# A change to a kernel

A Trainium2 kernel in raw Bass. Each change is traced through the code before it is run; then its result is given, and at the end why.

## The inputs

From the reference program:

~~~python
kernel_name = 'mk_decoder_preln_d1_seqx_r8_05e152'
~~~

The reference program's inputs, by name, type and shape:

~~~text
x: float32 [32, 128, 128]
ctx_1024: float32 [32, 128, 128]
L0_attn_w_qkv: float32 [384, 128]
L0_attn_w_out: float32 [128, 128]
L0_xattn_Wq: float32 [128, 128]
L0_xattn_bq: float32 [128]
L0_xattn_Wk: float32 [128, 128]
L0_xattn_bk: float32 [128]
L0_xattn_Wv: float32 [128, 128]
L0_xattn_bv: float32 [128]
L0_xattn_Wo: float32 [128, 128]
L0_xattn_bo: float32 [128]
L0_ffn_gate_w: float32 [128, 8]
L0_ffn_w1: float32 [8, 128, 512]
L0_ffn_w2: float32 [8, 512, 128]
~~~

## The kernel

This version passes the check below. Parts that the changes do not touch are left out, as marked.

~~~python
import math
from itertools import zip_longest
import numpy as np
import concourse.bass as bass
from concourse import mybir
P = 128
B = 32
HEADS, HD = 16, 8
BLK = 32
NBLK = P // BLK
G = 4
NG = HEADS // G
WIN = 2 * BLK
CROSS_FROM = 16
CHUNKS = 2 * NG
VD = HD + 1
VROW = G * VD
HALF = NG // 2
SELF_WINDOW, CROSS_WINDOW = 32, 16
SCALE = 1.0 / math.sqrt(HD)
EPS = 1e-5
MASKED = -1e30
E, F, TOPK = 8, 512, 2
FC = F // P
TOKENS = B * P
CAP = TOKENS + P
# ... lines 27 to 34 stand in the diff
C_MASKS = C_SIN + P
C_HEAD = C_MASKS + 4 * WIN
C_BEFORE = C_HEAD + G
C_IOTA = C_BEFORE + P
C_ROWNO = C_IOTA + E
C_REGION = C_ROWNO + 1
C_UPTO = C_REGION + E
C_END = C_UPTO + E * E
BLOCK_ORDER = (0, 2, 1, 3)
SELF_ORDER = (np.arange(HEADS)[:, None, None] * HD + np.arange(HD // 2)[None, :, None] + np.arange(2)[None, None, :] * (HD // 2)).reshape(-1)
def shape_constants():
    c = np.zeros((P, C_END), np.float32)
    c[:, C_IDENT:C_IDENT + P] = np.eye(P)
# ... lines 48 to 54 left out
    for first in range(2):
        for q in range(BLK):
            for k in range(WIN):
                key, at = k - BLK, q
                if first and key < 0:
                    own, cross = False, 0 <= k - CROSS_FROM < min(at + 1, CROSS_WINDOW - 1 - at)
                else:
                    own = key <= at and at - key < SELF_WINDOW
                    cross = key <= at and at - key < CROSS_WINDOW and (not first or key - (at - CROSS_WINDOW + 1) <= at)
                for n, allowed in enumerate((own, cross)):
                    c[q::BLK, C_MASKS + (2 * n + first) * WIN + k] = 0.0 if allowed else MASKED
# ... lines 66 to 73 left out
def build(nc, x_in, ctxT_in, consts_in, wself_in, wcross_in, cols_in, rows_in, gate_in, w1_in, w2_in, out):
# ... lines 75 to 78 left out
    with ctx:
        def sb(name, shape, dt=F32):
            return ctx.enter_context(nc.sbuf_tensor(name, shape, dt))
# ... lines 82 to 86 left out
        results = nc.dram_tensor("expert_results", [TOPK * TOKENS, P], F32, kind="Internal").ap()
# ... lines 88 to 95 left out
        w1 = sb("w1", [P, E * F])
        w2 = sb("w2", [P, E * F])
# ... lines 98 to 104 left out
        eps = sb("eps", [P, 1])
# ... lines 106 to 116 left out
        k_heads = sb("k_heads", [P, G, BLK + P])
        shift = sb("shift", [P, HEADS], BF16)
        probs = sb("probs", [P, 2, 2, HEADS // 2, BLK])
# ... lines 120 to 126 left out
        p_scores = ctx.enter_context(nc.psum_tensor("p_scores", [P, HEADS, P], F32))
        p_probsT, p_qk, p_v_bank, p_att_bank = pb("p_probsT"), pb("p_qk"), pb("p_v_bank"), pb("p_att_bank")
        p_v, p_xT, p_x3T, p_bvo = [p_v_bank[:, i * P:(i + 1) * P] for i in range(4)]
        p_att, p_attT, p_proj = p_att_bank[:, 0:NG * VROW], p_att_bank[:, 160:160 + P], p_att_bank[:, 288:288 + P]
        p_logits, p_place = p_att_bank[:, 416:416 + 2 * E], p_att_bank[:, 432:432 + (2 * TOPK + 1) * E]
        p_total = p_place[:, 2 * TOPK * E:]
        row = sb("row", [P, 4, TOPK, ROW])
# ... lines 134 to 138 left out
        top_atf = sb("top_atf", [P, 2, TOPK])
        ratio = sb("ratio", [P, 2, 1])
        ratio1 = sb("ratio1", [P, 2, 1])
        onehot = sb("onehot", [P, 2 * TOPK + 1, E], BF16)
        begin = sb("begin", [P, E])
        place = sb("place", [P, 2 * TOPK, E])
        mine = sb("mine", [P, 2 * TOPK, E])
        slot_f = sb("slot_f", [P, 2 * TOPK])
        slot_u = sb("slot_u", [P, 4, TOPK], U32)
        result_no = sb("result_no", [P, 2, TOPK])
# ... lines 149 to 151 left out
        nblocks_i = sb("nblocks_i", [P, E], I32)
        nblocks = sb("nblocks", [P, E])
        summands = sb("summands", [P, E, E])
        ends = sb("ends", [P, E])
        early_ends = sb("early_ends", [P, E + 1])
        early_blocks = sb("early_blocks", [P, E])
        late_start = sb("late_start", [P, E + 1])
        late_room = sb("late_room", [P, E])
        late_row = sb("late_row", [P, 1])
        euler = sb("euler", [P, 1])
        gap = sb("gap", [P, 2])
        skip = sb("skip", [P, E])
# ... lines 164 to 171 stand in the diff
        gotT = sb("gotT", [P, 2, P])
        hidden = sb("hidden", [P, 2, F])
        weighted = sb("weighted", [P, U, P])
        result_at = sb("result_at", [P, U], U32)
        p_hidden = [p_scores[:, i * G:(i + 1) * G, :].rearrange("p g k -> p (g k)") for i in range(2)]
        p_gotT = [p_scores[:, i * G, :] for i in range(2, 4)]
        p_y = [p_qk[:, 0:P], p_probsT[:, 0:P]]
        CH = 4
        back = sb("back", [P, B // CH, CH, TOPK, P])
        s_x = [sem(f"x_loaded{i}") for i in range(2)]
        s_consts, s_wself, s_w = sem("constants_loaded"), sem("self_weights_loaded"), sem("weights_loaded")
        s_moe_w = sem("expert_weights_loaded")
# ... lines 184 to 189 left out
        s_qkraw, s_cos, s_rot, s_qk = sem("qk_in_psum"), sem("turned_by_cos"), sem("turned_by_sin"), sem("qk_made")
# ... lines 191 to 203 left out
        s_place, s_slot, s_begun = sem("placing_steps"), sem("slots_made"), sem("begin_moved")
        s_sent = [sem(f"rows_sent{i}") for i in range(4)]
        s_pads, s_padsent, s_table, s_tab = sem("pads_made"), sem("pads_sent"), sem("table_steps"), sem("table_made")
        s_block, s_blockT = sem("table_on_partitions"), sem("table_in_psum")
# ... lines 208 to 216 left out
        def cv(at, n):
            return consts[:, at:at + n]
        def x_of(n):
            return x[:, bass.ts(n, P)]
        ident = cv(C_IDENT, P)
        def natural(tile):
            return tile.rearrange("p (lo hi k) -> p hi lo k", lo=2, k=BLK)
# ... lines 224 to 249 left out
        def runs(h, c, lead):
            return not isinstance(h, int) or 0 <= c + lead < B
        def wait(eng, s, value):
            if not isinstance(value, int) or value > 0:
# ... lines 254 to 256 left out
        LEAD = 6
        def table_at(which, i):
            return block_tab[0:1, which, bass.ds(i, 1)]
        POOL_CHUNKS = (2, 5)
        DVE_CHUNKS = tuple(t for t in range(B // CH) if t not in POOL_CHUNKS)
        def add_results(eng, compute, chunks, s_added):
            for m, t in enumerate(chunks):
                part = x[:, t * CH * P:(t + 1) * CH * P].rearrange("p (b d) -> p b d", d=P)
                eng.wait_ge(s_read[t], 16)
                for k in range(TOPK):
                    if k:
                        eng.wait_ge(s_added, TOPK * m + k)
                    compute.tensor_tensor(part, part, back[:, t, :, k, :], ALU.add).then_inc(s_added, 1)
        def send_pads(eng, experts):
            eng.wait_ge(s_pads, 3)
            for e in experts:
                first = eng.value_load(region_end[0:1, e:e + 1], min_val=e * CAP, max_val=(e + 1) * CAP - P)
                eng.dma_start(sent[bass.ds(first, P), :], pad_row[:, :]).then_inc(s_padsent, 16)
        @block.sync
        def _(sp):
# ... lines 277 to 285 left out
            sp.dma_start(sent[E * CAP:E * CAP + P, :], pad_row[:, :]).then_inc(s_padsent, 16)
            PART = E * F // (B // 2)
# ... lines 288 to 299 left out
            sp.wait_ge(s_tab, 1)
            for t in range(4):
                sp.wait_ge(s_sent[t], 16 * TOPK * len(range(t, EARLY_TILES, 4)))
            for i in range(LEAD):
# ... lines 304 to 306 left out
            for slot in range(U):
                sp.wait_ge(s_back[slot], 16 * len(range(slot, BLOCKS, U)))
# ... lines 309 to 312 left out
            for t in range(B // CH):
                if t in POOL_CHUNKS:
                    sp.wait_ge(s_sum_pool, TOPK * (POOL_CHUNKS.index(t) + 1))
                else:
                    sp.wait_ge(s_sum, TOPK * (DVE_CHUNKS.index(t) + 1))
                sp.dma_start(ov[:, t * CH:(t + 1) * CH, :], xs[:, t * CH:(t + 1) * CH, :]).then_inc(s_out, 16)
            sp.wait_ge(s_out, 16 * (B // CH))
        def attention(kind):
            base = B * kind
            own = kind == 0
            ahead = 1 if own else 0
            low = 0 if own else CROSS_FROM
            w = wself if own else wcross
            wq, wk, wv, wo = (
                [wpaired[:, 0, :], wpaired[:, 1, :], w[:, 4 * P:5 * P], w[:, 5 * P:6 * P]] if own
                else [w[:, i * P:(i + 1) * P] for i in range(4)])
            def exists(h, c, lead):
                return not isinstance(h, int) or 0 <= base + c + lead < 2 * B
            def folds_bias(h, c):
                return not own and isinstance(h, int) and c == FIRST
            def pe_step(h, c):
                def at(lead):
# ... lines 335 to 337 left out
                def v_bank_read():
                    if isinstance(h, int) and base + c == B + FIRST + 1:
# ... lines 340 to 342 left out
                    if isinstance(h, int) and (runs(h, c, 3) if own else exists(h, c, 2)):
                        wait(nc.tensor, s_xT, count(2 + ahead) + 1)
                if runs(h, c, 1):
# ... lines 346 to 349 left out
                    mask_from = 0 if isinstance(h, int) and c == -1 else low
                    for r in range(NG):
                        for j in range(NBLK):
                            nc.tensor.matmul(p_scores[j * BLK:(j + 1) * BLK, r * G:(r + 1) * G, mask_from:WIN],
                                             ident_bf[r * BLK:(r + 1) * BLK, r * BLK:(r + 1) * BLK],
                                             masks_bf[r * BLK:(r + 1) * BLK, kind, int(j == 0), mask_from:].unsqueeze(1).to_broadcast([BLK, G, WIN - mask_from]),
                                             start=True, stop=False, skip_group_check=True)
                    for half in range(2):
                        for r in range(2 * half, 2 * half + 2):
                            for j in range(NBLK):
                                mm = nc.tensor.matmul(p_scores[j * BLK:(j + 1) * BLK, r * G:(r + 1) * G, low:WIN],
                                                      qk[r * BLK:(r + 1) * BLK, 0, j * BLK:(j + 1) * BLK],
                                                      k_heads[r * BLK:(r + 1) * BLK, :, j * BLK + low:j * BLK + WIN],
                                                      start=False, stop=False, skip_group_check=True)
                        mm.then_inc(s_scores, 1)
                yield
                if own and runs(h, c, 3):
                    n = count(3)
                    nc.tensor.wait_ge(s_xT, n + 1)
                    wait(nc.tensor, s_raw, n)
# ... lines 370 to 378 stand in the diff
                    if not runs(h, c, 1):
                        wait(nc.tensor, s_qk, n)
                    slot = (c + 2) % 2
                    nc.tensor.matmul(p_qk[:, 0:P], wq, xnT[:, slot, :], start=True, stop=True)
                    nc.tensor.wait_ge(s_ctx[slot], 8 * TURN * h + 16 * ((c + 2) // 2 + 1))
                    nc.tensor.matmul(p_qk[:, P:2 * P], wk, natural(ctxT[:, slot, :]), start=True, stop=True).then_inc(s_qkraw, 1)
                yield
                if runs(h, c, -1):
                    n = count(-1)
                    nc.tensor.wait_ge(s_att, n + 1)
                    nc.tensor.transpose(p_attT, att[:, :], ident).then_inc(s_aTraw, 1)
                yield
# ... lines 391 to 397 left out
                if runs(h, c, 1):
                    n = count(1)
                    for half in range(2):
                        nc.tensor.wait_ge(s_max, 2 * n + 1 + half)
                        for r in range(2 * half, 2 * half + 2):
                            mm = nc.tensor.matmul(p_scores[:, r * G:(r + 1) * G, low:WIN], minus_ident_bf[:, :],
                                                  shift[:, r * G:(r + 1) * G].unsqueeze(2).to_broadcast([P, G, WIN - low]),
                                                  start=False, stop=True, skip_group_check=True)
                        mm.then_inc(s_shifted, 1)
# ... lines 407 to 409 left out
                if not own:
# ... lines 411 to 419 left out
                if runs(h, c, 2):
                    v_bank_read()
                    src = xnT[:, (c + 2) % 2, :] if own else ctxT[:, (c + 2) % 2, :]
                    for b in range(NBLK):
                        pos = b if own else BLOCK_ORDER.index(b)
                        for g in range(G):
                            mm = nc.tensor.matmul(p_v[g * BLK:(g + 1) * BLK, b * BLK:(b + 1) * BLK],
                                                  src[:, pos * BLK:(pos + 1) * BLK], group_cols(wv, g), start=True, stop=True)
                    mm.then_inc(s_vraw, 1)
                if not own and runs(h, c, -2):
                    n = at(-2)
# ... lines 431 to 433 left out
                    nc.tensor.transpose(p_x3T, xn3[:, (c - 2) % 4, :], ident).then_inc(s_x3Traw, 1)
                if runs(h, c, 3 + ahead):
# ... lines 436 to 439 left out
                    nc.tensor.transpose(p_xT, xn[:, (c + 3 + ahead) % 2, :], ident).then_inc(s_xTraw, 1)
# ... lines 441 to 444 left out
                if runs(h, c, 0):
# ... lines 446 to 452 left out
                    if not own:
                        route_bank(nc.tensor, h, c)
                    for r in range(NG):
                        if r % HALF == 0:
                            nc.tensor.wait_ge(s_pT, 2 * n + 1 + r // HALF)
                        for ks in range(2):
                            for j in range(NBLK):
                                mm = nc.tensor.matmul(p_att[j * BLK:(j + 1) * BLK, r * VROW:(r + 1) * VROW],
                                                      probsT[:, 4 * (r // HALF) + 2 * ks + r % HALF, j * BLK:(j + 1) * BLK],
                                                      values[:, slot, j + ks, r, :, :],
                                                      start=(ks == 0), stop=(ks == 1), skip_group_check=True)
                    mm.then_inc(s_attraw, 1)
            def turn_probs(half):
                for i in range(CHUNKS // 2):
                    ks, r = i // 2, i % 2
                    mm = nc.tensor.transpose(p_probsT[:, i * P:(i + 1) * P],
                                             probs[:, half, ks, r * G:(r + 1) * G, :].rearrange("p g k -> p (g k)"), ident)
                return mm
            def act_step(h, c):
                def at(lead):
# ... lines 473 to 475 left out
                def v_bank_written():
                    if isinstance(h, int) and base + c == B + FIRST:
# ... lines 478 to 480 left out
                    if runs(h, c, 3 + ahead) or (own and c == B - 3):
                        lead = 3 + ahead if runs(h, c, 3 + ahead) else 3
                        wait(nc.scalar, s_xTraw, count(lead) + 1)
                    if not own and runs(h, c, -2):
                        nc.scalar.wait_ge(s_x3Traw, at(-2) + 1)
# ... lines 486 to 496 left out
                if own and runs(h, c, 3):
                    n = count(3)
                    nc.scalar.wait_ge(s_qkraw, n + 1)
                    wait(nc.scalar, s_qk, n - 1)
                    nc.scalar.copy(raw[:, (c + 3) % 2, :, :].rearrange("p t k -> p (t k)"), p_qk[:, 0:2 * P]).then_inc(s_raw, 1)
                if not own and runs(h, c, 2):
                    n = count(2)
                    nc.scalar.wait_ge(s_qkraw, n + 1)
                    nc.scalar.activation(qk[:, 1, :], p_qk[:, P:2 * P], ACT.Identity, bias=cols[:, 1:2])
                    nc.scalar.activation(qk[:, 0, :], p_qk[:, 0:P], ACT.Identity, bias=cols[:, 0:1]).then_inc(s_qk, 1)
# ... lines 507 to 527 left out
                if not own and runs(h, c, -2):
# ... lines 529 to 531 left out
                if runs(h, c, 2):
# ... lines 533 to 538 left out
                    for g in range(G):
                        lo = g * BLK
                        a = nc.scalar.copy(values[lo:lo + BLK, slot, 1:, :, g, 0:HD],
                                           p_v[lo:lo + BLK, :].rearrange("p (b r d) -> p b r d", b=NBLK, d=HD))
# ... lines 543 to 546 left out
                if own and isinstance(h, int) and c == -4:
                    first_values()
                if not own:
                    fill_rows(h, c)
                    ratio_act(h, c)
            def first_values():
                nc.scalar.wait_ge(s_rows_w, 16)
                nc.scalar.wait_ge(s_zero, 6)
                for g in range(G):
                    lo = g * BLK
                    nc.scalar.activation(values[lo:lo + BLK, :, 0, :, g, 0:HD],
                                         group_cols(rows[lo:lo + BLK, 0:P], g).unsqueeze(1).to_broadcast([BLK, 4, NG, HD]),
                                         ACT.Copy, scale=-1.0).then_inc(s_zero, 1)
            def pool_step(h, c):
                def count(lead):
                    return TURN * h + (c + lead + base)
                if folds_bias(h, c):
                    nc.gpsimd.wait_ge(s_bvo_sb, 1)
                    nc.gpsimd.tensor_tensor(rows[:, P:2 * P], rows[:, P:2 * P], bv_out[:, :], ALU.add).then_inc(s_bias, 1)
                    nc.gpsimd.wait_ge(s_bias, 1)
                if own and runs(h, c, 2):
                    n = count(2)
                    slot = (c + 2) % 2
                    wait(nc.gpsimd, s_qk, n)
                    nc.gpsimd.wait_ge(s_swap[slot], 16 * TURN * h + 32 * ((c + 2) // 2 + 1))
                    plain(nc.gpsimd)
                    nc.gpsimd.tensor_tensor(turned_sin[:, :, :], swapped[:, slot, :, :], cv(C_SIN, P).unsqueeze(1).to_broadcast([P, 2, P]), ALU.mult).then_inc(s_rot, 1)
                if runs(h, c, 2):
                    n = count(2)
                    nc.gpsimd.wait_ge(s_qk, n + 1)
                    wait(nc.gpsimd, s_scores, 2 * n)
                    nc.gpsimd.tensor_tensor(k_heads[:, :, BLK:], qk[:, 1:2, :].to_broadcast([P, G, P]),
                                            cv(C_HEAD, G).unsqueeze(2).to_broadcast([P, G, P]), ALU.mult).then_inc(s_spread, 1)
                if not own and (not isinstance(h, int) or c < B):
                    route_pool(h, c, [c - 6])
                yield
                if not own and runs(h, c, 4):
                    nc.gpsimd.wait_ge(s_xn, count(4) + 1)
                    nc.gpsimd.tensor_tensor(x_of(TURN * h + (c + 4)), x_of(TURN * h + (c + 4)), rows[:, P:2 * P], ALU.add).then_inc(s_bo, 1)
                yield
                if runs(h, c, 5 + ahead) or (not own and runs(h, c, -1)):
                    n = count(5 + ahead)
                    both = 1 if own else 2
# ... lines 590 to 592 left out
                    if not own and runs(h, c, -2):
                        nc.gpsimd.wait_ge(s_xn3, TURN * h + (c - 1))
                    nc.gpsimd.tensor_tensor(var_eps[:, 0:both], mean_var[:, 0:both, 1:2].squeeze(2),
                                            eps[:, 0:1].to_broadcast([P, both]), ALU.add).then_inc(s_ve, 1)
                    nc.gpsimd.wait_ge(s_ve, n + 1)
                    nc.gpsimd.tensor_tensor(rstd[:, 0:both], var_eps[:, 0:both], minus_half[:, 0:1].to_broadcast([P, both]), ALU.pow).then_inc(s_rstd, 1)
                if not own and isinstance(h, int) and c in LAST_SENDS:
                    route_pool(h, c, LAST_SENDS[c])
            def add_result(h, c):
                if runs(h, c, -1):
                    n = TURN * h + (c - 1 + base)
                    nc.vector.wait_ge(s_proj, n + 1)
                    if not own:
                        nc.vector.wait_ge(s_bo, n - base + 1)
                    nc.vector.tensor_tensor(x_of(TURN * h + (c - 1)), x_of(TURN * h + (c - 1)), p_proj, ALU.add).then_inc(s_res, 1)
            def normalise(h, c):
                norm_now, norm3_now = runs(h, c, 4 + ahead), not own and runs(h, c, -2)
                if norm_now or norm3_now:
                    n = TURN * h + (c + 4 + ahead + base)
                    nc.vector.wait_ge(s_rstd, n + 1)
                    if norm_now:
                        if not runs(h, c, 1):
                            wait(nc.vector, s_xTraw, n - 1)
                        nc.vector.tensor_scalar(xn[:, (c + ahead) % 2, :], x_of(TURN * h + (c + 4 + ahead)), mean_var[:, 0, 0:1], rstd[:, 0:1],
                                                    ALU.subtract, ALU.mult).then_inc(s_xn, 1)
                    if norm3_now:
                        wait(nc.vector, s_rows, TURN * h + (c - 5))
                        nc.vector.tensor_scalar(xn3[:, (c - 2) % 4, :], x_of(TURN * h + (c - 2)), mean_var[:, 1, 0:1], rstd[:, 1:2],
                                                    ALU.subtract, ALU.mult).then_inc(s_xn3, 1)
            def turn_qk(h, c):
# ... lines 623 to 626 left out
                nc.vector.tensor_tensor(turned_cos[:, :, :], raw[:, (c + 2) % 2, :, :], cv(C_COS, P).unsqueeze(1).to_broadcast([P, 2, P]), ALU.mult).then_inc(s_cos, 1)
# ... lines 628 to 630 left out
                nc.vector.tensor_tensor(qk[:, :, :], turned_cos[:, :, :], turned_sin[:, :, :], ALU.add).then_inc(s_qk, 1)
            def statistics(h, c):
                n = TURN * h + (c + 5 + ahead + base)
                if not (runs(h, c, 5 + ahead) or (not own and runs(h, c, -1))):
                    return
                if isinstance(h, int):
                    wait(nc.vector, s_rstd, n)
                if runs(h, c, 5 + ahead):
                    if own and isinstance(h, int) and c == -2:
                        nc.vector.wait_ge(s_x[1], 64)
                    if isinstance(h, int):
                        plain(nc.vector)
                    nc.vector.bn_stats(stats[:, 0, :], x_of(TURN * h + (c + 5 + ahead))).then_inc(s_stats, 1)
                if not own and runs(h, c, -1):
# ... lines 645 to 651 left out
                if not own and runs(h, c, -1):
# ... lines 653 to 656 left out
            def dve_step(h, c):
                def at(lead):
                    return TURN * h + (c + lead)
                def count(lead):
                    return TURN * h + (c + lead + base)
                if runs(h, c, 1):
                    n = count(1)
                    for half in range(2):
                        nc.vector.wait_ge(s_scores, 2 * n + 1 + half)
                        nc.vector.tensor_reduce(shift[:, half * 8:half * 8 + 8], p_scores[:, half * 8:half * 8 + 8, low:WIN],
                                                AX.X, ALU.max).then_inc(s_max, 1)
                yield
                if not own and isinstance(h, int) and c > B - 2:
# ... lines 670 to 678 stand in the diff
                    turn_qk(h, c)
                    add_result(h, c)
                    normalise(h, c)
                    yield
                    statistics(h, c)
                    yield
                else:
                    normalise(h, c)
                    add_result(h, c)
                    route_dve_bank(h, c)
                    route_dve(h, c)
                    if isinstance(h, int):
# ... lines 691 to 694 left out
                if runs(h, c, 0):
# ... lines 696 to 700 left out
                    nc.vector.tensor_tensor(att[:, :].rearrange("p (h d) -> p h d", d=HD), heads[:, :, 0:HD],
                                            inv_sum[:, :, :].to_broadcast([P, HEADS, HD]), ALU.mult).then_inc(s_att, 1)
            return pe_step, act_step, pool_step, dve_step
        def n_is_first(n):
            return isinstance(n, int) and n == 0
# ... lines 706 to 714 left out
        def route_pe(h, c):
            n = TURN * h + (c - 3)
            if runs(h, c, -3):
                nc.tensor.wait_ge(s_x3T, n + 1)
                if isinstance(h, int) and c > B:
# ... lines 720 to 727 left out
            if now:
                nc.tensor.wait_ge(s_onehot, pair + 1)
                mm = nc.tensor.matmul(p_place, before_bf[:, :], onehot[:, :, :].rearrange("p g e -> p (g e)"), start=True, stop=False,
                                      skip_group_check=True)
                for g in range(2 * TOPK):
                    mm = nc.tensor.matmul(p_place[:, (g + 1) * E:], ones_bf[:, :],
                                          onehot[:, g:g + 1, :].to_broadcast([P, 2 * TOPK - g, E]), start=False, stop=(g == 2 * TOPK - 1),
                                          skip_group_check=True)
                mm.then_inc(s_placed, 1)
# ... lines 737 to 749 left out
        def fill_rows(h, c):
            if runs(h, c, -4):
                n = TURN * h + (c - 4)
                t = c % 4
                if not isinstance(h, int) or c - 4 >= 4:
                    nc.scalar.wait_ge(s_sent[t], 32 * h + 32 * ((c - 4) // 4))
                nc.scalar.wait_ge(s_xn3, n + 1)
                nc.scalar.copy(row[:, t, :, 0:P], xn3[:, t:t + 1, :].to_broadcast([P, TOPK, P])).then_inc(s_rows, 1)
        def ratio_act(h, c):
            now, pair = choosing(h, c)
            if now and not (isinstance(h, int) and c >= B):
# ... lines 761 to 765 left out
        def ratio_pool(c):
            _, pair = choosing(0, c)
            nc.gpsimd.wait_ge(s_choose, CHOOSE_STEPS * pair + 3)
            nc.gpsimd.tensor_tensor(gap[:, :], top[:, :, 1:2].squeeze(2), top[:, :, 0:1].squeeze(2), ALU.subtract).then_inc(s_gap, 1)
            nc.gpsimd.wait_ge(s_gap, (c - B) // 2 + 1)
            nc.gpsimd.wait_ge(s_place, PLACE_STEPS * pair - PLACE_STEPS + 4)
            plain(nc.gpsimd)
            nc.gpsimd.tensor_tensor(ratio[:, :, :].squeeze(2), euler[:, 0:1].to_broadcast([P, 2]), gap[:, :], ALU.pow).then_inc(s_ratio, 1)
        def route_pool(h, c, tiles):
            for tile in tiles:
                if isinstance(h, int) and not 0 <= tile < B:
# ... lines 777 to 781 left out
                for k in range(TOPK):
                    nc.gpsimd.indirect_dma_start(out=sent, out_offset=bass.IndirectOffsetOnAxis(ap=slot_u[:, t, k:k + 1], axis=0),
                                                 in_=row[:, t, k, :], in_offset=None).then_inc(s_sent[t], 16)
        def route_dve_bank(h, c):
            V = nc.vector
            now, pair = choosing(h, c)
            if now:
                V.wait_ge(s_gate, 2 * pair + 2)
                V.tensor_copy(logits[:, :, :], p_logits.rearrange("p (t e) -> p t e", t=2)).then_inc(s_choose, 1)
            now, pair = placing(h, c)
            if now:
                V.wait_ge(s_placed, pair + 1)
                wait(V, s_begun, pair)
                V.tensor_tensor(place[:, :, :], begin[:, :].unsqueeze(1).to_broadcast([P, 2 * TOPK, E]),
                                p_place[:, 0:2 * TOPK * E].rearrange("p (g e) -> p g e", e=E), ALU.add).then_inc(s_place, 1)
                V.wait_ge(s_place, PLACE_STEPS * pair + 1)
                V.tensor_tensor(begin[:, :], begin[:, :], p_total, ALU.add).then_inc(s_begun, 1)
        def route_dve(h, c):
            V = nc.vector
            now, pair = choosing(h, c)
            if now:
# ... lines 803 to 816 left out
                done(V.tensor_copy(top_atf[:, :, :], top_at[:, :, 0:TOPK]))
                needs(6)
                wait(V, s_placed, pair)
                V.tensor_tensor(onehot[:, 0:2 * TOPK, :], cv(C_IOTA, E).unsqueeze(1).to_broadcast([P, 2 * TOPK, E]),
                                top_atf[:, :, :].rearrange("p t k -> p (t k)").unsqueeze(2).to_broadcast([P, 2 * TOPK, E]),
                                ALU.is_equal).then_inc(s_onehot, 1)
            now, pair = placing(h, c)
            if now:
# ... lines 825 to 829 left out
                done(V.tensor_scalar(ratio1[:, :, :], ratio[:, :, :], 1.0, None, ALU.add))
                half = slice((c - 5) % 4, (c - 5) % 4 + 2)
                if not isinstance(h, int) or c - 5 >= 4:
                    for t in range(half.start, half.stop):
                        V.wait_ge(s_sent[t], 32 * h + 32 * ((c - 5) // 4))
# ... lines 835 to 837 left out
                done(V.tensor_tensor(row[:, half, 1, P:P + 1], row[:, half, 0, P:P + 1], ratio[:, :, :], ALU.mult))
                needs(1)
                V.wait_ge(s_onehot, pair + 1)
                done(V.tensor_tensor(mine[:, :, :], place[:, :, :], onehot[:, 0:2 * TOPK, :], ALU.mult))
                done(V.tensor_copy(row[:, half, :, P + 1:P + 2].squeeze(3), result_no[:, :, :]))
                needs(5)
                done(V.tensor_reduce(slot_f[:, :], mine[:, :, :], AX.X, ALU.add))
                needs(6)
                done(V.tensor_scalar(result_no[:, :, :], result_no[:, :, :], float(2 * TOPK), None, ALU.add))
                needs(8)
                V.tensor_copy(slot_u[:, half, :].rearrange("p t k -> p (t k)"), slot_f[:, :]).then_inc(s_slot, 1)
        def step_of_table(op):
            op.then_inc(s_table, 1)
            table_steps[0] += 1
            nc.vector.wait_ge(s_table, table_steps[0])
        table_steps = [0]
        number = consts[:, C_ROWNO:C_ROWNO + 1]
        def blocks_of(first_rows, spare):
            V = nc.vector
            step_of_table(V.tensor_tensor(nblocks[:, :], begin[:, :], first_rows, ALU.subtract))
            step_of_table(V.tensor_scalar(count_i[:, :], nblocks[:, :], float(spare), None, ALU.add))
            step_of_table(V.tensor_scalar(nblocks_i[:, :], count_i[:, :], 7, None, ALU.arith_shift_right))
        def ends_of_blocks():
            V = nc.vector
            step_of_table(V.tensor_copy(nblocks[:, :], nblocks_i[:, :]))
            step_of_table(V.tensor_tensor(summands[:, :, :], cv(C_UPTO, E * E).rearrange("p (e b) -> p e b", b=E),
                                          nblocks[:, :].unsqueeze(1).to_broadcast([P, E, E]), ALU.mult))
            step_of_table(V.tensor_reduce(ends[:, :], summands[:, :, :], AX.X, ALU.add))
        def passed_blocks():
            V = nc.vector
# ... lines 868 to 893 stand in the diff
            step_of_table(V.tensor_tensor(early_blocks[:, :], early_ends[:, 1:E + 1], early_ends[:, 0:E], ALU.subtract))
            step_of_table(V.scalar_tensor_tensor(out=late_start[:, 0:E], in0=early_blocks[:, :], scalar=float(P), in1=cv(C_REGION, E), op0=ALU.mult, op1=ALU.add))
            step_of_table(V.tensor_tensor(late_room[:, :], late_start[:, 1:E + 1], late_start[:, 0:E], ALU.subtract))
            step_of_table(V.scalar_tensor_tensor(out=late_row[:, :], in0=number, scalar=float(P), in1=late_start[:, 0:1], op0=ALU.mult, op1=ALU.add))
        def late_blocks():
            V = nc.vector
            V.wait_ge(s_begun, B // 2)
            V.tensor_copy(region_end[:, :], begin[:, :]).then_inc(s_pads, 1)
            blocks_of(late_start[:, 0:E], P - 1)
            ends_of_blocks()
        def late_table():
            V = nc.vector
            step_of_table(V.scalar_tensor_tensor(out=skip[:, :], in0=nblocks[:, :], scalar=-float(P), in1=late_room[:, :], op0=ALU.mult, op1=ALU.add))
# ... lines 907 to 916 stand in the diff
            turns = (BLOCKS - LEAD - LOOP_BLOCKS_FROM) // U
            cols = {}
            for c in range(first, LOOP_BLOCKS_FROM):
                step(0, c, cols)
            with eng.Fori(0, turns) as h:
                cols = {}
                for c in range(LOOP_BLOCKS_FROM, LOOP_BLOCKS_FROM + U):
                    step(h, c, cols)
            cols = {}
            for c in range(LOOP_BLOCKS_FROM + U * turns, BLOCKS + 1):
                step(0, c, cols)
        def go(step, pieces):
# ... lines 929 to 931 left out
        def block_there(h, c, lead):
            return not isinstance(h, int) or 0 <= c + lead < BLOCKS
        def expert_pe(h, c, _):
            n = U * h + c
            if block_there(h, c, 0):
# ... lines 937 to 940 left out
                for f in range(FC):
                    mm = nc.tensor.matmul(p_hidden[half][:, f * P:(f + 1) * P], w1_now[:, half, f * P:(f + 1) * P], gotT[:, half, :],
                                          start=True, stop=True)
                mm.then_inc(s_up, 1)
            if block_there(h, c, -1):
# ... lines 946 to 949 left out
                for f in range(FC):
                    mm = nc.tensor.matmul(p_y[half], hidden[:, half, f * P:(f + 1) * P], w2_now[:, half, f * P:(f + 1) * P],
                                          start=(f == 0), stop=(f == FC - 1))
                mm.then_inc(s_down, 1)
            if block_there(h, c, 2):
                nc.tensor.wait_ge(s_got[(c + 2) % U], 16 * h + 16 * ((c + 2) // U + 1))
                wait(nc.tensor, s_gT, n + 1)
                nc.tensor.transpose(p_gotT[c % 2], got[:, (c + 2) % U, 0:P], ident).then_inc(s_gTraw, 1)
        def first_row(i):
            return nc.scalar.value_load(table_at(1, i), min_val=0, max_val=E * CAP)
        def read_rows(h, c, lead):
            slot = (c + lead) % U
            n = U * h + (c + lead)
            if not isinstance(h, int) or c + lead >= U:
                nc.scalar.wait_ge(s_y, n + 1 - U)
# ... lines 965 to 977 stand in the diff
                wait(nc.scalar, s_down, n - 1)
                nc.scalar.activation(hidden[:, half, :], p_hidden[half][:, :], ACT.Gelu).then_inc(s_gelu, 1)
# ... lines 980 to 985 stand in the diff
                if c + lead not in cols:
                    cols[c + lead] = nc.vector.value_load(table_at(0, n + lead), min_val=0, max_val=(E - 1) * F)
                return cols[c + lead]
            if block_there(h, c, 2):
                at = col(2)
                wait(nc.vector, s_up, n + 1)
                nc.vector.tensor_copy(w1_now[:, c % 2, :], w1[:, bass.ds(at, F)]).then_inc(s_w1_now, 1)
            if block_there(h, c, -1):
                slot = (c - 1) % U
                nc.vector.wait_ge(s_down, n)
                if not isinstance(h, int) or c - 1 >= U:
                    nc.vector.wait_ge(s_back[slot], 16 * h + 16 * ((c - 1) // U))
                nc.vector.wait_ge(s_got[slot], 16 * h + 16 * ((c - 1) // U + 1))
                nc.vector.tensor_copy(result_at[:, slot:slot + 1], got[:, slot, P + 1:P + 2])
                nc.vector.tensor_scalar(weighted[:, slot, :], p_y[(c - 1) % 2], got[:, slot, P:P + 1], None, ALU.mult).then_inc(s_y, 1)
            if block_there(h, c, 1):
                at = col(1)
                wait(nc.vector, s_down, n)
                nc.vector.tensor_copy(w2_now[:, (c + 1) % 2, :], w2[:, bass.ds(at, F)]).then_inc(s_w2_now, 1)
        def expert_pool(h, c, _):
            n = U * h + c
            if block_there(h, c, -1):
                slot = (c - 1) % U
                nc.gpsimd.wait_ge(s_y, n)
                plain(nc.gpsimd)
                nc.gpsimd.indirect_dma_start(out=results, out_offset=bass.IndirectOffsetOnAxis(ap=result_at[:, slot:slot + 1], axis=0),
                                             in_=weighted[:, slot, :], in_offset=None,
                                             bounds_check=TOPK * TOKENS - 1, oob_is_err=False).then_inc(s_back[slot], 16)
        kinds = [attention(0), attention(1)]
        @block.tensor
        def _(pe):
# ... lines 1017 to 1026 left out
            go(steps[B - 1], ALL)
            expert_pe(0, 1, None)
            go(steps[B], 3)
            expert_pe(0, 2, None)
            go(steps[B], ALL)
            expert_pe(0, 3, None)
            expert_pe(0, 4, None)
            go(steps[B + 1], ALL)
            expert_pe(0, 5, None)
            expert_pe(0, 6, None)
            go(steps[B + 2], ALL)
            expert_pe(0, 7, None)
            expert_pe(0, 8, None)
# ... lines 1040 to 1046 stand in the diff
            act.dma_start(consts[:, :], consts_in).then_inc(s_consts, 16)
            act.dma_start(rows[:, :], rows_in.partition_broadcast(P)).then_inc(s_rows_w, 16)
            act.dma_start(wcross[:, :], wcross_in).then_inc(s_w, 16)
            act.dma_start(cols[:, :], cols_in).then_inc(s_w, 16)
            act.dma_start(bvcol[:, :], rows_in[0:P].rearrange("(p o) -> p o", o=1)).then_inc(s_w, 16)
            act.dma_start(gate[:, :], gate_in).then_inc(s_w, 16)
            act.wait_ge(s_wself, 16)
            for t in range(2):
                nc.scalar.copy(wpaired[:, t, :].rearrange("p (h d e) -> p h d e", d=HD // 2, e=2),
# ... lines 1056 to 1065 stand in the diff
            expert_act(0, 2, None)
            go(steps[B], ALL)
            expert_act(0, 3, None)
            expert_act(0, 4, None)
            go(steps[B + 1], ALL)
            expert_act(0, 5, None)
            expert_act(0, 6, None)
            go(steps[B + 2], ALL)
            expert_act(0, 7, None)
            expert_act(0, 8, None)
            go(steps[B + 3], ALL)
            expert_steps(act, expert_act, 9)
        @block.gpsimd
        def _(pool):
            nc.gpsimd.memset(k_heads[:, :, :], 0.0).then_inc(s_zero, 1)
            pool.wait_ge(s_consts, 16)
            pool.wait_ge(s_const, 9)
            pool.wait_ge(s_zero, 6)
            attend(pool, kinds[0][2], kinds[1][2])
            steps = {c: kinds[1][2](0, c) for c in range(B - 1, B + 4)}
            go(steps[B - 1], ALL)
            expert_pool(0, 1, None)
            expert_pool(0, 2, None)
            go(steps[B], ALL)
            ratio_pool(B)
# ... lines 1091 to 1100 stand in the diff
            add_results(pool, nc.gpsimd, POOL_CHUNKS, s_sum_pool)
        @block.vector
        def _(dve):
            nc.vector.memset(eps[:, :], EPS).then_inc(s_const, 1)
            nc.vector.memset(minus_half[:, :], -0.5).then_inc(s_const, 1)
            nc.vector.memset(ones_bf[:, :], 1.0).then_inc(s_const, 1)
            nc.vector.memset(onehot[:, 2 * TOPK:, :], 0.0).then_inc(s_const, 1)
            nc.vector.memset(values[:, :, :, :, :, :], 0.0).then_inc(s_zero, 1)
            dve.wait_ge(s_zero, 2)
            every = values[:, :, :, :, :, :].rearrange("p s b r g v -> p (s b r) g v")
            for g in range(G):
# ... lines 1112 to 1117 stand in the diff
            nc.vector.memset(pad_row[:, :], 0.0).then_inc(s_pads, 1)
            dve.wait_ge(s_consts, 16)
            nc.vector.tensor_copy(ident_bf[:, :], ident).then_inc(s_const, 1)
            nc.vector.tensor_scalar(minus_ident_bf[:, :], ident, -1.0, None, ALU.mult).then_inc(s_const, 1)
            nc.vector.tensor_copy(masks_bf[:, :, :, :].rearrange("p n f k -> p (n f k)"), cv(C_MASKS, 4 * WIN)).then_inc(s_const, 1)
            nc.vector.tensor_copy(before_bf[:, :], cv(C_BEFORE, P)).then_inc(s_const, 1)
            nc.vector.tensor_copy(begin[:, :], cv(C_REGION, E)).then_inc(s_const, 1)
            rowno = consts[:, C_ROWNO:C_ROWNO + 1]
            for t in range(2):
                for k in range(TOPK):
                    nc.vector.tensor_scalar(result_no[:, t, k:k + 1], rowno, float(B * TOPK), float(t * TOPK + k), ALU.mult, ALU.add).then_inc(s_const, 1)
            dve.wait_ge(s_pads, 1)
            nc.vector.tensor_scalar(pad_row[:, P + 1:P + 2], rowno, float(TOPK * TOKENS), None, ALU.add).then_inc(s_pads, 1)
# ... lines 1131 to 1145 left out
            go(steps[B + 1], 2)
            expert_dve(0, 3, cols)
            expert_dve(0, 4, cols)
            go(steps[B + 1], ALL)
            expert_dve(0, 5, cols)
            left_by_early()
            expert_dve(0, 6, cols)
            go(steps[B + 2], ALL)
            expert_dve(0, 7, cols)
            expert_dve(0, 8, cols)
            go(steps[B + 3], ALL)
            expert_dve(0, 9, cols)
            late_blocks()
# ... lines 1159 to 1165 stand in the diff
    f = lambda a: np.asarray(a)
    qkv, wo = f(i["L0_attn_w_qkv"]), f(i["L0_attn_w_out"])
    half = np.arange(P).reshape(HEADS, 2, HD // 2)[:, ::-1].reshape(-1)
    q, k, v = qkv[0:P], qkv[P:2 * P], qkv[2 * P:]
    order = np.concatenate([np.arange(b * BLK, (b + 1) * BLK) for b in BLOCK_ORDER])
    c = np.ascontiguousarray
    return {
        "x_in": c(f(i["x"])),
        "ctxT_in": c(f(i["ctx_1024"])[:, order].transpose(0, 2, 1)),
        "consts_in": shape_constants(),
        "wself_in": c(np.concatenate([q.T, q[half].T, k.T, k[half].T, v.T, wo.T], axis=1)),
        "wcross_in": c(np.concatenate([f(i["L0_xattn_W" + s]).T for s in "qkvo"], axis=1)),
        "cols_in": c(np.stack([f(i["L0_xattn_bq"]), f(i["L0_xattn_bk"])], axis=1)),
        "rows_in": c(np.concatenate([f(i["L0_xattn_bv"]), f(i["L0_xattn_bo"])])),
        "gate_in": c(f(i["L0_ffn_gate_w"])),
        "w1_in": c(f(i["L0_ffn_w1"]).transpose(1, 0, 2).reshape(P, E * F)),
        "w2_in": c(f(i["L0_ffn_w2"]).reshape(E, FC, P, P).transpose(2, 0, 1, 3).reshape(P, E * F)),
# ... lines 1183 to 1193 left out
~~~

## The check

Each version is built for the chip and then run in the instruction-level simulator with its race detector on. The run must end, and the outputs must be finite and agree with the reference within bounds. A version can fail by a data race, a semaphore race, a deadlock, NaN or inf, wrong values, a read of memory that it has not written, or a refusal by the build. The simulator fills memory that was never written with NaN and refuses most reads of bytes that still belong to an earlier tile.

## Change 1, to the kernel above

~~~diff
--- before.py
+++ after.py
@@ -27,8 +27,8 @@
 ROW = P + 4
 BLOCKS = (TOKENS * TOPK + E * (P - 1)) // P
 U = 8
-EARLY, EARLY_TILES = 30, 22
-assert EARLY <= (EARLY_TILES * P * TOPK - E * (P - 1)) // P and EARLY_TILES % 2 == 0
+EARLY, EARLY_TILES = 30, 20
+assert EARLY <= (EARLY_TILES * P * TOPK - E * (P - 1)) // P and EARLY <= BLK and EARLY_TILES % 2 == 0
 C_IDENT = 0
 C_COS = C_IDENT + P
 C_SIN = C_COS + P
@@ -164,8 +164,11 @@
         past = sb("past", [P, 2, E])
         block_sum = sb("block_sum", [P, 2])
         block_f = sb("block_f", [P, 2])
+        early_f = sb("early_f", [P, 2, BLK])
+        early_row = sb("early_row", [P, 2, BLK])
+        unread = sb("unread", [P, 1])
         block_tab = sb("block_tab", [P, 2, BLOCKS], I32)
-        p_blocks = [p_qk[:, 2 * P:4 * P], p_v_bank[:, 0:2 * P]]
+        p_block = p_v_bank[:, 0:2 * P]
         got = sb("got", [P, U, ROW])
         w1_now = sb("w1_now", [P, 2, F])
         w2_now = sb("w2_now", [P, 2, F])
@@ -370,9 +373,6 @@
                     tokens = xnT[:, (c + 3) % 2, :]
                     nc.tensor.matmul(p_qk[:, 0:P], wq, tokens, start=True, stop=True)
                     nc.tensor.matmul(p_qk[:, P:2 * P], wk, tokens, start=True, stop=True).then_inc(s_qkraw, 1)
-                if not own and isinstance(h, int) and c == B - 2:
-                    nc.tensor.wait_ge(s_qk, 2 * B)
-                    table_pe(0)
                 if not own and runs(h, c, 2):
                     n = count(2)
                     nc.tensor.wait_ge(s_xT, n + 1)
@@ -670,9 +670,9 @@
                     normalise(h, c)
                     yield
                     add_result(h, c)
+                    route_dve_bank(h, c)
                     statistics(h, c)
                     yield
-                    route_dve_bank(h, c)
                     route_dve(h, c)
                     yield
                 elif own:
@@ -868,26 +868,22 @@
             step_of_table(V.tensor_tensor(past[:, 0, :], number.to_broadcast([P, E]), ends[:, :], ALU.is_ge))
             step_of_table(V.tensor_tensor(past[:, 1, :], past[:, 0, :], skip[:, :], ALU.mult))
             step_of_table(V.tensor_reduce(block_sum[:, :], past[:, :, :], AX.X, ALU.add))
-        def table_to_row(late, at, n):
-            V = nc.vector
-            V.wait_ge(s_blockT, late + 1)
-            V.tensor_copy(block_tab[0:1, :, at:at + n], p_blocks[late][0:1, :].rearrange("p (w b) -> p w b", w=2)[:, :, 0:n]).then_inc(s_tab, 1)
-            V.wait_ge(s_tab, late + 1)
         def early_table(c):
             V = nc.vector
-            if c == EARLY_TILES + 3:
+            if c == EARLY_TILES + 4:
                 V.wait_ge(s_begun, EARLY_TILES // 2)
                 blocks_of(cv(C_REGION, E), 0)
-            if c == EARLY_TILES + 4:
+            if c == EARLY_TILES + 5:
                 ends_of_blocks()
-            if c == EARLY_TILES + 5:
                 step_of_table(V.tensor_scalar(skip[:, :], nblocks[:, :], -float(P), float(CAP), ALU.mult, ALU.add))
+            if c == EARLY_TILES + 6:
                 passed_blocks()
-            if c == EARLY_TILES + 6:
-                step_of_table(V.tensor_scalar(block_f[:, 0:1], block_sum[:, 0:1], float(E - 1), float(F), ALU.min, ALU.mult))
-                V.scalar_tensor_tensor(out=block_f[:, 1:2], in0=number, scalar=float(P), in1=block_sum[:, 1:2], op0=ALU.mult, op1=ALU.add).then_inc(s_block, 1)
-            if c == B - 2:
-                table_to_row(0, 0, EARLY)
+                step_of_table(V.tensor_scalar(early_f[:, 0, 0:1], block_sum[:, 0:1], float(E - 1), float(F), ALU.min, ALU.mult))
+                step_of_table(V.scalar_tensor_tensor(out=early_f[:, 1, 0:1], in0=number, scalar=float(P), in1=block_sum[:, 1:2], op0=ALU.mult, op1=ALU.add))
+            if c == EARLY_TILES + 7:
+                step_of_table(V.transpose(early_row[0:BLK, :, :].rearrange("p w b -> p (w b)"), early_f[0:BLK, :, :].rearrange("p w b -> p (w b)")))
+                V.tensor_copy(block_tab[0:1, :, 0:EARLY], early_row[0:1, :, 0:EARLY]).then_inc(s_tab, 1)
+                V.wait_ge(s_tab, 1)
         def left_by_early():
             V = nc.vector
             step_of_table(V.tensor_scalar(early_ends[:, 1:E + 1], ends[:, :], float(EARLY), None, ALU.min))
@@ -907,10 +903,10 @@
             passed_blocks()
             step_of_table(V.tensor_scalar(block_f[:, 0:1], block_sum[:, 0:1], float(E - 1), float(F), ALU.min, ALU.mult))
             V.tensor_scalar(block_f[:, 1:2], block_sum[:, 1:2], late_row[:, 0:1], float(E * CAP), ALU.add, ALU.min).then_inc(s_block, 1)
-        def table_pe(late):
-            nc.tensor.wait_ge(s_block, late + 1)
+        def table_pe():
+            nc.tensor.wait_ge(s_block, 1)
             for which in range(2):
-                mm = nc.tensor.matmul(p_blocks[late][0:1, which * P:(which + 1) * P], block_f[:, which:which + 1], ident, start=True, stop=True)
+                mm = nc.tensor.matmul(p_block[0:1, which * P:(which + 1) * P], block_f[:, which:which + 1], ident, start=True, stop=True)
             mm.then_inc(s_blockT, 1)
         LOOP_BLOCKS_FROM = EARLY - LEAD + 1
         def expert_steps(eng, step, first):
@@ -965,13 +961,6 @@
             nc.scalar.dma_start(got[:, slot, :], sent[bass.ds(first_row(n), P), :]).then_inc(s_got[slot], 16)
         def expert_act(h, c, _):
             n = U * h + c
-            if isinstance(h, int) and c + LEAD == EARLY:
-                nc.scalar.wait_ge(s_tab, 2)
-                for t in range(4):
-                    nc.scalar.wait_ge(s_sent[t], 16 * TOPK * B // 4)
-                nc.scalar.wait_ge(s_padsent, 16 * (E + 1))
-            if c >= 0 and block_there(h, c, LEAD):
-                read_rows(h, c, LEAD)
             if block_there(h, c, 0):
                 half = c % 2
                 nc.scalar.wait_ge(s_up, n + 1)
@@ -980,6 +969,13 @@
             if block_there(h, c, 2):
                 nc.scalar.wait_ge(s_gTraw, n + 3)
                 nc.scalar.copy(gotT[:, c % 2, :], p_gotT[c % 2]).then_inc(s_gT, 1)
+            if isinstance(h, int) and c + LEAD == EARLY:
+                nc.scalar.wait_ge(s_tab, 2)
+                for t in range(4):
+                    nc.scalar.wait_ge(s_sent[t], 16 * TOPK * B // 4)
+                nc.scalar.wait_ge(s_padsent, 16 * (E + 1))
+            if c >= 0 and block_there(h, c, LEAD):
+                read_rows(h, c, LEAD)
         def expert_dve(h, c, cols):
             n = U * h + c
             def col(lead):
@@ -1040,7 +1036,7 @@
             go(steps[B + 3], ALL)
             for c in (9, 10, 11):
                 expert_pe(0, c, None)
-            table_pe(1)
+            table_pe()
             expert_steps(pe, expert_pe, 12)
         @block.scalar
         def _(act):
@@ -1056,10 +1052,11 @@
                                wself[:, 2 * t * P:(2 * t + 1) * P].rearrange("p (h e d) -> p h d e", d=HD // 2, e=2)).then_inc(s_paired, 1)
             attend(act, kinds[0][1], kinds[1][1])
             steps = {c: kinds[1][1](0, c) for c in range(B - 1, B + 4)}
-            nc.scalar.activation(hidden[0:1, 0, 0:1], eps[0:1, 0:1], ACT.Gelu)
             act.wait_ge(s_tab, 1)
-            for c in (-2, -1, 0):
-                expert_act(0, c, None)
+            expert_act(0, -2, None)
+            expert_act(0, -1, None)
+            nc.scalar.activation(unread[0:1, :], eps[0:1, 0:1], ACT.Gelu)
+            expert_act(0, 0, None)
             go(steps[B - 1], ALL)
             expert_act(0, 1, None)
             go(steps[B], 2)
@@ -1091,10 +1088,10 @@
             expert_pool(0, 3, None)
             expert_pool(0, 4, None)
             go(steps[B + 1], ALL)
-            for c in (5, 6, 7):
+            expert_pool(0, 5, None)
+            ratio_pool(B + 2)
+            for c in (6, 7, 8):
                 expert_pool(0, c, None)
-            ratio_pool(B + 2)
-            expert_pool(0, 8, None)
             expert_pool(0, 9, None)
             go(steps[B + 3], ALL)
             expert_steps(pool, expert_pool, 10)
@@ -1112,6 +1109,7 @@
                 nc.vector.memset(every[g * BLK:(g + 1) * BLK, :, g, HD:VD], 1.0).then_inc(s_zero, 1)
             nc.vector.memset(mean_var[:, :, :], 1.0)
             nc.vector.memset(early_ends[:, 0:1], 0.0)
+            nc.vector.memset(early_f[:, :, :], 0.0)
             nc.vector.memset(late_start[:, E:E + 1], float(E * CAP))
             nc.vector.memset(euler[:, :], math.e).then_inc(s_const, 1)
             nc.vector.memset(row[:, :, :, P + 2:ROW], 0.0)
@@ -1159,7 +1157,9 @@
             expert_dve(0, 10, cols)
             late_table()
             expert_dve(0, 11, cols)
-            table_to_row(1, EARLY, BLOCKS - EARLY)
+            dve.wait_ge(s_blockT, 1)
+            nc.vector.tensor_copy(block_tab[0:1, :, EARLY:], p_block[0:1, :].rearrange("p (w b) -> p w b", w=2)[:, :, 0:BLOCKS - EARLY]).then_inc(s_tab, 1)
+            dve.wait_ge(s_tab, 2)
             expert_steps(dve, expert_dve, 12)
             add_results(dve, nc.vector, DVE_CHUNKS, s_sum)
 def laid_out(i):
~~~

### Trace

1. The hunks, in order.
- Constants: `EARLY_TILES` goes from 22 to 20, and the assert gains `EARLY <= BLK`.
- Buffers: `early_f` and `early_row` ([P,2,32] fp32) and `unread` [P,1] are new. `p_blocks` shrinks to `p_block`, in `p_v_bank`.
- `pe_step`: the `wait_ge(s_qk, 2 * B)` and `table_pe(0)` at c = B-2 go.
- `dve_step`, c > B-2: `route_dve_bank` moves before `statistics`.
- `early_table`: shifted to c = T+4..T+7, it now ends in a DVE transpose and a copy to `block_tab`. `table_to_row` goes.
- `table_pe`: one use, waits `s_block` 1.
- `expert_act`: `read_rows` and its c = 24 waits move to the end.
- ACT start: the Gelu warm-up moves and writes `unread`.
- Pool: `ratio_pool(B + 2)` moves before `expert_pool` 6.
- DVE start: memset of `early_f`. DVE end: the late table is copied inline with `s_blockT` 1 and `s_tab` 2.

2. Constants. BLOCKS = (8192 + 1016)//128 = 71. The assert needs 30 <= (20·256 - 1016)//128 = 4104//128 = 32, then 30 <= 32, and 20 is even. With `spare` 0, `arith_shift_right` by 7 floors each expert's count. At least 4104/128 full blocks exist, hence at least 30. The assert line closes this.

3. Is `begin` at exactly 20 tiles when `blocks_of` reads it? `half = slice((c - 5) % 4, ... + 2)` places tiles c-5 and c-4, on odd c, as pair (c-5)/2. At c = 23 pair 9 runs, which gives `s_begun` 10. The read is at c = 24 with `s_begun` >= 20//2 = 10, and the next change of `begin` is pair 10 at c = 25, later on the same engine. The floor shift into `nblocks_i` is step-waited at c = 24, so the c = 25 update of `begin` does not reach it. c = 24 reads exactly 20 tiles.

4. Does c = 24 get a Python-integer h, so that `early_table` is called? The call and the loop limits are left out. TURN follows from `32 * h + 32 * ((c - 4) // 4)`: one visit of each of four slots per h, so TURN = 4. The cross loop cannot pass c = 26, since `statistics` needs c+5 < 32. A loop starting at a multiple of four ends at 23 at the latest. A start at 9 would end at 24 and skip the call. The printed lines do not decide this and it stays a small risk.

5. Table arithmetic. c = 24: three steps. c = 25: `ends_of_blocks`, then `skip` from `nblocks`. c = 26: `passed_blocks`, then the two `early_f` columns. Each goes through `step_of_table`, which increments and waits `s_table` with a Python count kept in emission order. `past[:, 1]` reads `skip`, written a step earlier. Formulas equal the removed ones, with `early_f` in place of `block_f`. Every read has a wait in front.

6. The transpose. Input and output are [32, 64] fp32. The Trainium skill's VectorE and DMA pages say a DVE transpose works in independent 32×32 blocks, SBUF to SBUF, with both dims multiples of 32. Block w covers columns 32w..32w+31. Row 0 of output block w is column 0 of input block w over partitions 0..31, so `early_row[0, w, b] = early_f[b, w, 0]`. b = 0 is the first block, b = 15 a middle one, b = 29 the last used. Start partitions are both 0. The skill does not say fp32 is refused.

7. Who writes the other 31 columns of `early_f`? `memset(early_f[:, :, :], 0.0)` covers all of them, so no NaN enters. It has no increment. The later `memset(pad_row...)` increments `s_pads`, and DVE does `wait_ge(s_pads, 1)`. DVE is a strict FIFO, so that wait covers the memset well before c = 26.

8. The copy reads `early_row[0:1, :, 0:30]` after the step wait and casts whole numbers to I32: (E-1)·F = 3584 and row numbers below E·CAP, all exact in fp32. It writes columns 0..29, increments `s_tab` to 1, then waits. The late copy writes columns 30..70, 41 wide, from `p_block`, and brings `s_tab` to 2. ACT reads columns from 30 only after `wait_ge(s_tab, 2)`.

9. Semaphore counts. `s_block` is now incremented only by `late_table`, once, and `table_pe` waits 1. `s_blockT` is incremented once and DVE waits 1. Both dropped by one on each side.

10. Does `p_qk` lose protection with the removed `s_qk` wait? The bank is next written as `p_y[0]` by the down matmul of block 0. That needs `hidden` from the ACT Gelu, and ACT issues it after its `p_qk` reads of the last tile (c = 29), in FIFO order. The wait guarded the removed write. `p_block` still follows `s_block`, which DVE raises only in the late table.

11. SP now starts sooner: `s_tab` 1, then `s_sent[t]` >= 32·5 = 160 for each t. Could tile 20's increments fill in for tile 16's? `fill_rows` of tile 20 waits `s_sent[0]` >= 32·5 first, so tile 20's sends follow tile 16's completion. Early blocks are full blocks made of tiles 0..19, so later sends hit other rows of `sent`.

12. `route_dve_bank` before `statistics`: can DVE block on PE while PE needs these statistics? `normalise(c)` uses rstd from `statistics(c-1)`, and PE at c transposes `xn3` made by `normalise(c)`, already issued. The gate at c needs tile c-3, transposed at c-1. `add_result`, which precedes the bank step, already waits `s_proj` of step c. In step B, PE runs 3 pieces, `expert_pe` 2, then the rest, so the `s_proj` wait already reaches past that expert. In step B+1 DVE runs experts 3 and 4 after two pieces, before the bank read. DVE lines for steps B-1 and B are left out, so an expert between old pieces 3 and 4 cannot be excluded outright.

13. `expert_act`. At c, `read_rows` fetches block c+6 and waits `s_y` >= c-1, i.e. block c-2, the same `got` slot. At c = 2 that is 1; at c = 24 it is 23. PE at c needs block c+2, fetched four steps earlier. Gelu(c) and the `gotT` copy need nothing from the fetch of c+6. At c = 24 the `s_tab` 2 wait depends on DVE after expert 11, which needs rows fetched by step 5 or 7. No cycle forms.

14. Warm-up Gelu: `eps` is read as before, `unread` has no other user. It follows the `gotT` copies of blocks 0 and 1, and expert 0 has its own `s_up` wait.

15. Pool: `ratio_pool(34)` uses pair 15 and waits `s_choose` from DVE step B+2, which comes after `expert_dve` 6. Does DVE need `expert_pool` 6 or later before that? `s_back` is first waited at c = 9, on slot 0, from `expert_pool` 1. So no. The overwrite of `ratio` waits place step 4 of pair 14, and counting `place`, `ratio1`, the hidden reciprocal step and the `row` product, the product reading `ratio` is fourth. `s_gap` reaches 2 as waited.

16. Space: 516 bytes per partition more. The total cannot be formed and the growth is small.

17. Weighing. No fault follows from the printed lines. The riskiest new access is the transpose of `early_f`, closed by the full memset and by `step_of_table`. What remains is the hidden loop limit at c = 24, the hidden DVE interleave at step B, and acceptance of an fp32 DVE transpose. The forecast is that the run ends with correct values.

Verdict before the run: it passes the check (chance of passing: 82 in 100).

### Result

The version passed the check. It also gave the right result on a Trainium2 chip.

## Why change 1 passed

A near version failed with a data race:

~~~text
PsumBankConflict: PSUM bank conflict (core 0): DVE READ(p_att_bank) and the earlier PE WRITE(p_att_bank) both use PSUM bank 7, partitions 0-31, and nothing orders them: the earlier instruction is PE instruction #6306 and engine DVE is only synchronized with PE instructions through #6305.
Prior Instruction I-4269 :  PE Matmult out=[dt.float32@p_att_bank_set+288:[[512, 128], [1, 128]]] in=[dt.float32@wcross_set+384:[[512, 128], [1, 128]], dt.float32@attT_set:[[128, 128], [1, 128]]] start_tensor_calc=True stop_tensor_calc=True tile_size=(128, 128) tile_position=(0, 0)  update:S[proj_in_psum]++1
[cut]
~~~

From that version to this one:

~~~diff
--- before.py
+++ after.py
@@ -670,6 +670,6 @@
                     normalise(h, c)
                     yield
+                    add_result(h, c)
                     route_dve_bank(h, c)
-                    add_result(h, c)
                     statistics(h, c)
                     yield
~~~

The easiest place to break is `route_dve_bank`, moved ahead of `statistics`. It reads `p_logits` or `p_place` from `p_att_bank`, where PE also writes `p_proj`. Its own waits, `s_gate` and `s_placed`, cover PE only up to the gate or placing matmul. The line that closes this is in `add_result`: `nc.vector.wait_ge(s_proj, n + 1)`, issued earlier on DVE, so the projection matmul has finished before the bank is read.

The near version put `route_dve_bank` before `add_result`. Its message names a DVE read and PE instruction #6306, a Matmult at `p_att_bank_set+288` that updates `proj_in_psum`, with DVE synchronized only through #6305. Offset 288 is `p_proj`. The columns differ from the logits or placing columns, but the bank is the same. The message does not say which of the three DVE reads in `route_dve_bank` it was (`p_logits`, `p_place` or `p_total`).

The rule is in both the message and the Trainium skill's PSUM page: two engines may not touch one bank and quadrant unordered, whatever the columns. The old kernel called `route_dve_bank` after `statistics`, which also follows `add_result`, so the same wait protected it. The near version on a chip: not run. PE writes that follow the projection are ordered by lines partly left out, such as the body of `route_bank`; the pass shows no conflict there.

The trace in hindsight. The forecast was right. Step 12 came nearest: "`add_result`, which precedes the bank step, already waits `s_proj` of step c". It used that fact only against deadlock and never asked whether `p_proj` and the moved read share a bank, so the real risk was left open. Step 17 ranked the transpose as riskiest instead.



Step 4 rested on hidden loop limits. Step 12 rested on a hidden DVE interleave and a hidden place for the projection matmul, and step 15 on a hidden reciprocal step. The result settles that `early_table` runs in time, that the interleave does not deadlock and that the fp32 transpose is accepted, on the chip too.

To carry over. When a read of a shared PSUM bank moves to an earlier place on its engine, list every access to that bank by another engine, other columns included, and find the wait that orders each one: ahead of the new place for those before the read, on the other engine for those after it. A wait inside a neighbouring call, such as `s_proj` in `add_result`, may be the only one that does.
